# A change to a kernel

A Trainium2 kernel in raw Bass. Each change is traced through the code before it is run; then its result is given, and at the end why.

## The inputs

The reference program's inputs, by name, type and shape:

~~~text
dense_ctx: float32 [512, 16]
ids: int32 [512, 32]
tbl_0: float32 [1250, 32]
tbl_1: float32 [125000, 32]
tbl_2: float32 [125000, 32]
tbl_3: float32 [125000, 32]
tbl_4: float32 [12500, 32]
tbl_5: float32 [12500, 32]
tbl_6: float32 [1250, 32]
tbl_7: float32 [1250, 32]
tbl_8: float32 [125000, 32]
tbl_9: float32 [12500, 32]
tbl_10: float32 [12500, 32]
tbl_11: float32 [125000, 32]
tbl_12: float32 [12500, 32]
tbl_13: float32 [1000, 32]
tbl_14: float32 [125000, 32]
tbl_15: float32 [1000, 32]
tbl_16: float32 [12500, 32]
tbl_17: float32 [125000, 32]
tbl_18: float32 [1000, 32]
tbl_19: float32 [12500, 32]
tbl_20: float32 [1000, 32]
tbl_21: float32 [1000, 32]
tbl_22: float32 [1000, 32]
tbl_23: float32 [1000, 32]
tbl_24: float32 [1250, 32]
tbl_25: float32 [1000, 32]
tbl_26: float32 [1250, 32]
tbl_27: float32 [1000, 32]
tbl_28: float32 [1000, 32]
tbl_29: float32 [1000, 32]
tbl_30: float32 [1250, 32]
tbl_31: float32 [1250, 32]
W_top1: float32 [272, 512]
b_top1: float32 [512]
W_top2: float32 [512, 256]
b_top2: float32 [256]
W_top3: float32 [256, 1]
L0_rec_filter_0: float32 [1, 1024, 128]
L0_rec_filter_1: float32 [1, 4096, 128]
~~~

## The kernel

This version passes the check below.

~~~python
from contextlib import ExitStack
import numpy as np
import concourse.bass as bass
from concourse import mybir
F32 = mybir.dt.float32
F32R = mybir.dt.float32r
I32 = mybir.dt.int32
U32 = mybir.dt.uint32
ALU = mybir.AluOpType
ACT = mybir.ActivationFunctionType
AX = mybir.AxisListType
B, F, D, N, DENSE = 512, 32, 32, 128, 16
TOP1, TOP2 = 512, 256
STACK = 64 + DENSE + 1
TOP_LOADS = 6
P = 128
BT = P // D
GB = 16
DT = P // GB
TILES = B // BT
TG = 4
GROUPS = TILES // TG
COLS = TG * P
KP = 5
SH = P // F
BANK = 512
HB = BANK // N
NK = F // HB
RING = 6
SLOTS = 3
BUFS = 3
LASTK = KP - 1
WHOLE = 1
SPLIT = KP - WHOLE
WARM_UP = 10
FIRST_ROWS = SLOTS * TG
PICKS = {"first": 0, 0: 1, 1: 2, 2: 3, 3: 4, 4: 5}
PICK_ORDER = (4, 0, 1, 2, 3)
W1_LOADS = 4
ACT_BANKS = ((0, 1, 3, 5, 6),) * TG
DVE_BANKS = tuple(tuple(k for k in range(NK) if k not in a) for a in ACT_BANKS)
FOLD = 6
HALVES = 2
def signals(banks, g, u, k):
    if k < 0:
        g, u, k = (g, u - 1, k + NK) if u else (g.plus(-1), TG - 1, k + NK)
    return g.times(sum(map(len, banks)), sum(map(len, banks[:u])) + sum(x <= k for x in banks[u]))
class Group:
    def __init__(self, i, r):
        self.i, self.r = (i if 0 <= r < SLOTS else i + r // SLOTS), r % SLOTS
    def plus(self, n):
        return Group(self.i, self.r + n)
    def times(self, k, add=0):
        return self.i * (SLOTS * k) + (self.r * k + add)
    def uses(self, k):
        return self.i * k + k
def wait(engine, semaphore, value):
    if not isinstance(value, int) or value > 0:
        engine.wait_ge(semaphore, value)
def over_groups(engine, body):
    body(Group(0, 0), 0)
    body(Group(0, 1), 1)
    loops = (GROUPS - 2) // SLOTS - 1
    with engine.Fori(0, loops) as i:
        for r in range(2, 2 + SLOTS):
            body(Group(i, r), None)
    for g in range(2 + SLOTS * loops, GROUPS):
        body(Group(g // SLOTS, g % SLOTS), g)
LAST = Group((GROUPS - 1) // SLOTS, (GROUPS - 1) % SLOTS)
def tower(nc, ids, bounds, copy_of, ones_of_b, picks, table, dense_x, dense_w, w0a, w0b, w1, wt1, wt2, bt2, wt3, y):
    ctx = ExitStack()
    with ctx:
        def sb(name, shape, dt=F32):
            return ctx.enter_context(nc.sbuf_tensor(name, shape, dt))
        def sem(name):
            return ctx.enter_context(nc.semaphore(name))
        et = nc.dram_tensor("et_scratch", [2 * F, B * D], F32, kind="Internal").ap()
        ids_sb = sb("ids_sb", [P, TILES], I32)
        idf = sb("idf", [P, TILES])
        neg = sb("neg", [P, TILES])
        bounds_sb = sb("bounds_sb", [P, 3])
        rows = sb("rows", [P, TILES + TG], U32)
        rows_now = sb("rows_now", [P, SLOTS, TG], U32)
        gat = sb("gat", [P, SLOTS, TG * D])
        es = sb("es", [P, SLOTS, TG, F])
        first = sb("first", [P, COLS])
        second = sb("second", [P, KP, COLS])
        z = sb("z", [P, KP, COLS])
        z_hi = sb("z_hi", [P, KP, COLS], F32R)
        z_lo = sb("z_lo", [P, KP, COLS], F32R)
        copy_sb = sb("copy_sb", [P, 2])
        picks_sb = sb("picks_sb", [P, BT, 2, P + P // 2])
        c_both = sb("c_both", [P, SLOTS, 2 * COLS], F32R)
        w0_sum = sb("w0_sum", [P, KP, N])
        w0_hi = sb("w0_hi", [P, KP, N], F32R)
        w0_lo = sb("w0_lo", [P, KP, N], F32R)
        w1_hi = sb("w1_hi", [P, F, N], F32R)
        w1_lo = sb("w1_lo", [P, F, N], F32R)
        prod = sb("prod", [P, BUFS, F // 2, N, 2])
        csum = sb("csum", [P, SLOTS, N, TG])
        c1_parts = sb("c1_parts", [P, N, TG])
        c1 = sb("c1", [P, SLOTS, N])
        ones_b = sb("ones_b", [P, GB])
        h0 = sb("h0", [P, B])
        dense_x_sb = sb("dense_x_sb", [STACK, B])
        dense_w_sb = sb("dense_w_sb", [STACK, TOP1])
        dense_x_r = sb("dense_x_r", [STACK, B], F32R)
        dense_w_r = sb("dense_w_r", [STACK, TOP1], F32R)
        h0_hi = sb("h0_hi", [P, B], F32R)
        h0_lo = sb("h0_lo", [P, B], F32R)
        h1 = sb("h1", [P, B])
        c1_end = sb("c1_end", [P, TG, N])
        wt1_sb = sb("wt1_sb", [P, 2, TOP1])
        wt1_hi = sb("wt1_hi", [P, 2, TOP1], F32R)
        wt1_lo = sb("wt1_lo", [P, 2, TOP1], F32R)
        wt2_sb = sb("wt2_sb", [P, TOP1 // P, TOP2])
        bt2_sb = sb("bt2_sb", [P, TOP2 // P])
        wt3_sb = sb("wt3_sb", [P, TOP2 // P])
        y_sb = sb("y_sb", [1, B])
        w1_raw, w0_raw = (prod[:, b, :, :, :].rearrange("p a n t -> p (a n t)").rearrange("p (h n) -> p h n", n=N)
                          for b in (2, 1))
        c_hi, c_lo = c_both[:, :, 0:COLS], c_both[:, :, COLS:2 * COLS]
        w0a_sb = w0_raw[:, 0:KP, :]
        w0b_sb = w0_raw[:, KP:2 * KP, :]
        a1_hi, a1_lo = (x[:, 0:TOP1 // P * HB, :].rearrange("p (k h) n -> p k (h n)", h=HB) for x in (w1_hi, w1_lo))
        a2 = second[:, 0:2, :]
        wt2_hi, wt2_lo = (x[:, 0:2, :].rearrange("p a (k n) -> p (a k) n", n=TOP2) for x in (z_hi, z_lo))
        h1_hi, h1_lo = z_hi[:, 3, :], z_lo[:, 3, :]
        ps_y = ctx.enter_context(nc.psum_tensor("ps_y", [P, RING, BANK], F32))
        ps_c = ctx.enter_context(nc.psum_tensor("ps_c", [P, COLS], F32))
        ps_h1 = ctx.enter_context(nc.psum_tensor("ps_h1", [P, B], F32))
        ids_in = sem("ids_in")
        w0_in = sem("w0_in")
        w1_in = [sem(f"w1_in{n}") for n in range(W1_LOADS)]
        top_in = sem("top_in")
        rows_step = sem("rows_step")
        rows_past = sem("rows_past")
        w_ready = sem("w_ready")
        w1_hi_ready = sem("w1_hi_ready")
        w1_lo_ready = sem("w1_lo_ready")
        picks_zeroed = sem("picks_zeroed")
        picks_in = sem("picks_in")
        picked = sem("picked")
        first_copied = sem("first_copied")
        w0_step = sem("w0_step")
        ones_in = sem("ones_in")
        rows_staged = sem("rows_staged")
        pool_passed = sem("pool_passed")
        sp_passed = sem("sp_passed")
        gathered = [sem(f"gathered{s}") for s in range(SLOTS)]
        et_written = sem("et_written")
        pairs_in = [sem(f"pairs_in{k}") for k in range(KP)]
        es_ready = sem("es_ready")
        z_ready = sem("z_ready")
        z_hi_ready = sem("z_hi_ready")
        z_lo_ready = sem("z_lo_ready")
        l0_done = sem("l0_done")
        c_hi_ready = sem("c_hi_ready")
        c_lo_ready = sem("c_lo_ready")
        first_c_hi = sem("first_c_hi")
        first_c_lo = sem("first_c_lo")
        h0_done = sem("h0_done")
        y_ready = sem("y_ready")
        act_scaled = sem("act_scaled")
        dve_scaled = sem("dve_scaled")
        folded = sem("folded")
        reduced = sem("reduced")
        parts_rectified = sem("parts_rectified")
        c1_ready = sem("c1_ready")
        h1_done = sem("h1_done")
        end_rectified = sem("end_rectified")
        h1_hi_ready = sem("h1_hi_ready")
        h1_ready = sem("h1_ready")
        stacked_rest = sem("stacked_rest")
        h1_lo_ready = sem("h1_lo_ready")
        last_h1_lo = sem("last_h1_lo")
        top_hi_ready = sem("top_hi_ready")
        top_lo_ready = sem("top_lo_ready")
        a1_hi_ready = sem("a1_hi_ready")
        a1_lo_ready = sem("a1_lo_ready")
        mm_top = sem("mm_top")
        act_top = sem("act_top")
        y_out = sem("y_out")
        block = ctx.enter_context(nc.Block())
        def buffer_of(g, u):
            return (TG * g.r + u) % BUFS
        def before(g, u, n=1):
            return (g, u - n) if u >= n else (g.plus(-1), u + TG - n)
        def bank_of(g, u, k):
            return (NK * (TG * g.r + u) + k) % RING
        free = [ps_y[:, bank_of(LAST, TG - 1, k), :] for k in range(NK - RING, NK)]
        ps_a1, ps_a2, ps_out = [ps_c[:, :]] + free[:3], free[3:5], free[5]
        early, late = slice(0, GB * (GROUPS - 1)), slice(GB * (GROUPS - 1), B)
        @block.sync
        def _(sp):
            sp.dma_start(ids_sb[:, :], ids).then_inc(ids_in, 16)
            sp.dma_start(bounds_sb[:, :], bounds).then_inc(ids_in, 16)
            def filters(n):
                fields = slice(n * F // W1_LOADS, (n + 1) * F // W1_LOADS)
                sp.dma_start(w1_raw[:, fields, :], w1[:, fields, :]).then_inc(w1_in[n], 16)
            filters(0)
            sp.dma_start(w0a_sb, w0a).then_inc(w0_in, 16)
            sp.dma_start(w0b_sb, w0b).then_inc(w0_in, 16)
            sp.dma_start(copy_sb[:, :], copy_of).then_inc(w0_in, 16)
            sp.wait_ge(picks_zeroed, 1)
            for q in range(BT):
                sp.dma_start(picks_sb[q * F:(q + 1) * F, q, :, :], picks).then_inc(picks_in, 16)
            sp.dma_start(ones_b[:, :], ones_of_b).then_inc(ones_in, 16)
            sp.wait_ge(gathered[0], 16 * TG)
            for n in range(1, W1_LOADS):
                filters(n)
            def stage(g):
                sp.dma_start(rows_now[:, g.r, :], rows[:, bass.ds(g.times(TG), TG)]).then_inc(rows_staged, 16)
            def pairs(g, following=False):
                cols = g.times(COLS)
                sp.wait_ge(gathered[g.r], g.uses(16 * TG))
                sp.sem_inc(sp_passed, 1)
                if following:
                    stage(g.plus(1))
                for copy in range(2):
                    here = et[copy * F:(copy + 1) * F, bass.ds(cols, COLS)].rearrange("f (b c) -> b f c", b=BT)
                    sp.dma_start(here, gat[:, g.r, :]).then_inc(et_written, 16)
                sp.wait_ge(et_written, g.times(32))
                sp.sem_inc(sp_passed, 1)
                wait(sp, z_ready, g.times(KP))
                sp.sem_inc(sp_passed, 1)
                row = B * D
                lead = et[0:1, bass.ds(cols, COLS)]
                def shifted(rows_on, step):
                    return bass.AP(tensor=lead.tensor, offset=lead.offset + rows_on * row,
                                   ap=[[row, F], [step, SH], [1, COLS]])
                sp.dma_start(first[:, :], shifted(0, 0)).then_inc(pairs_in[0], 16)
                for k in range(KP):
                    sp.dma_start(second[:, k, :], shifted(SH * k, row if k < LASTK else 0)).then_inc(pairs_in[k], 16)
            for g in range(1, SLOTS):
                pairs(Group(0, g))
            sp.wait_ge(rows_step, 10)
            sp.wait_ge(rows_past, 1)
            stage(Group(0, SLOTS))
            sp.dma_start(wt1_sb[:, :, :], wt1[0:2 * P, :].rearrange("(k p) n -> p k n", p=P)).then_inc(top_in, 16)
            sp.dma_start(dense_w_sb[:, :], dense_w).then_inc(top_in, 16)
            sp.dma_start(wt2_sb[:, :, :], wt2.rearrange("(k p) n -> p k n", p=P)).then_inc(top_in, 16)
            sp.dma_start(wt3_sb[:, :], wt3).then_inc(top_in, 16)
            sp.dma_start(bt2_sb[:, :], bt2).then_inc(top_in, 16)
            sp.dma_start(dense_x_sb[:, :], dense_x).then_inc(top_in, 16)
            def body(g, number):
                if number is None or number + SLOTS < GROUPS:
                    pairs(g.plus(SLOTS), number is None or number + SLOTS + 1 < GROUPS)
            over_groups(sp, body)
            sp.wait_ge(act_top, 3)
            sp.dma_start(y, y_sb[:, :]).then_inc(y_out, 16)
            sp.wait_ge(y_out, 16)
        @block.gpsimd
        def _(pool):
            def gather(g, tiles):
                if 0 in tiles:
                    pool.wait_ge(es_ready, g.times(1, 1 - SLOTS))
                    wait(pool, et_written, g.times(32, -32 * SLOTS))
                    pool.wait_ge(rows_staged, g.times(16, 16 * (1 - SLOTS)))
                    pool.sem_inc(pool_passed, 1)
                for u in tiles:
                    pool.indirect_dma_start(
                        out=gat[:, g.r, u * D:(u + 1) * D], out_offset=None, in_=table,
                        in_offset=bass.IndirectOffsetOnAxis(ap=rows_now[:, g.r, u:u + 1], axis=0),
                    ).then_inc(gathered[g.r], 16)
            def split_z(g, k):
                pool.wait_ge(z_hi_ready, g.times(SPLIT, k + 1 - WHOLE))
                wait(pool, l0_done, g.times(1))
                nc.gpsimd.tensor_tensor(z_lo[:, k, :], z[:, k, :], z_hi[:, k, :].bitcast(F32),
                                        ALU.subtract).then_inc(z_lo_ready, 1)
            def multiply(g, k):
                pool.wait_ge(pairs_in[k], g.times(32 if k == 0 else 16))
                if k < WHOLE:
                    wait(pool, l0_done, g.times(1))
                else:
                    wait(pool, z_lo_ready, g.times(SPLIT, k + 1 - KP))
                nc.gpsimd.tensor_tensor(z[:, k, :], first[:, :], second[:, k, :], ALU.mult).then_inc(z_ready, 1)
            def fold(g, u):
                last_bank = 2 * FOLD // HB - 1
                pool.wait_ge(act_scaled, signals(ACT_BANKS, g, u, last_bank))
                pool.wait_ge(dve_scaled, signals(DVE_BANKS, g, u, last_bank))
                buf = buffer_of(g, u)
                low, high = prod[:, buf, 0:FOLD // 2, :, :], prod[:, buf, FOLD // 2:FOLD, :, :]
                nc.gpsimd.tensor_tensor(high, high, low, ALU.add).then_inc(folded, 1)
            nc.gpsimd.memset(picks_sb[:, :, :, :], 0.0).then_inc(picks_zeroed, 1)
            pool.wait_ge(rows_step, 5)
            for n in range(FIRST_ROWS):
                pool.indirect_dma_start(
                    out=gat[:, n // TG, n % TG * D:(n % TG + 1) * D], out_offset=None, in_=table,
                    in_offset=bass.IndirectOffsetOnAxis(ap=rows[:, n:n + 1], axis=0),
                ).then_inc(gathered[n // TG], 16)
            Z_AT_FIRST = {0: ((1, 0), (1, 1), (1, 2)), 1: ((1, 3), (1, 4)), 3: ((2, 0),)}
            Z_LO_AT_FIRST = {1: (1,), 2: (2, 3, 4)}
            Z_AT = {0: ((1, 1), (1, 2), (1, 3)), 1: ((1, 4),), 3: ((2, 0),)}
            Z_LO_AT = {1: (1, 2), 2: (3, 4)}
            def body(g, number):
                more = number is None or number + 1 < GROUPS
                for u in range(TG):
                    products = (Z_AT_FIRST if number == 0 else Z_AT).get(u, ())
                    splits = (Z_LO_AT_FIRST if number == 0 else Z_LO_AT).get(u, ()) if more else ()
                    for n in range(max(len(products), len(splits))):
                        if n < len(products) and (number is None or number + products[n][0] < GROUPS):
                            multiply(g.plus(products[n][0]), products[n][1])
                        if n < len(splits):
                            split_z(g.plus(1), splits[n])
                    if u >= 2 and (number is None or number + SLOTS < GROUPS):
                        gather(g.plus(SLOTS), ((0,), (1, 2, 3))[u - 2])
                    fold(g, u)
                    if number == GROUPS - 1 and u < 3:
                        low, whole, high, rounded = remainders[u]
                        pool.wait_ge(top_hi_ready, rounded)
                        nc.gpsimd.tensor_tensor(low, whole, high.bitcast(F32), ALU.subtract).then_inc(top_lo_ready, 1)
            remainders = ((wt1_lo[:, :, :], wt1_sb[:, :, :], wt1_hi[:, :, :], 1), (wt2_lo, wt2_sb[:, :, :], wt2_hi, 4),
                          (h0_lo[:, :], h0[:, :], h0_hi[:, :], 5))
            over_groups(pool, body)
            pool.wait_ge(h1_ready, 1)
            pool.wait_ge(h1_hi_ready, 1)
            nc.gpsimd.tensor_tensor(h1_lo[:, early], h1[:, early], h1_hi[:, early].bitcast(F32),
                                    ALU.subtract).then_inc(h1_lo_ready, 1)
        @block.scalar
        def _(act):
            def split_z(g, k):
                act.wait_ge(z_ready, g.times(KP, k + 1))
                wait(act, l0_done, g.times(1))
                nc.scalar.activation(z_hi[:, k, :], z[:, k, :], ACT.Copy,
                                     scale=copy_sb[:, 0:1] if k == LASTK else 1.0).then_inc(z_hi_ready, 1)
            def rectify_first(tiles, hi_ready):
                act.wait_ge(l0_done, 1)
                cols = slice(tiles.start * P, tiles.stop * P)
                nc.scalar.activation(c_hi[:, 0, cols], ps_c[:, cols], ACT.Relu).then_inc(hi_ready, 1)
            def rectify_hi(g):
                act.wait_ge(l0_done, g.times(1, 1))
                if not isinstance(g.i, int) or g.i > 0:
                    act.wait_ge(h0_done, g.times(1, 1 - SLOTS))
                nc.scalar.activation(c_hi[:, g.r, :], ps_c[:, :], ACT.Relu).then_inc(c_hi_ready, 1)
            def rectify_parts(g):
                act.wait_ge(reduced, g.times(TG * HALVES, TG * HALVES))
                wait(act, c1_ready, g.times(1))
                nc.scalar.activation(c1_parts[:, :, :], csum[:, g.r, :, :], ACT.Relu).then_inc(parts_rectified, 1)
            def round_top(out, whole):
                nc.scalar.activation(out, whole, ACT.Copy).then_inc(top_hi_ready, 1)
            def rectify_end(u):
                act.wait_ge(reduced, LAST.times(TG * HALVES, (u + 1) * HALVES))
                nc.scalar.activation(c1_end[:, u, :], csum[:, LAST.r, :, u], ACT.Relu).then_inc(end_rectified, 1)
            def scale(g, u, k):
                if k == ACT_BANKS[u][0]:
                    if u == 0:
                        act.wait_ge(es_ready, g.times(1, 1))
                    wait(act, reduced, g.times(TG * HALVES, (u + 1 - BUFS) * HALVES))
                act.wait_ge(y_ready, g.times(TG * NK, u * NK + k + 1))
                for j in range(HB):
                    h = HB * k + j
                    last = nc.scalar.activation(prod[:, buffer_of(g, u), h // 2, :, h % 2],
                                                ps_y[:, bank_of(g, u, k), j * N:(j + 1) * N], ACT.Copy,
                                                scale=es[:, g.r, u, h:h + 1])
                last.then_inc(act_scaled, 1)
            def round_w1(banks):
                for k in banks:
                    act.wait_ge(w1_in[k * W1_LOADS // NK], 16)
                    nc.scalar.activation(w1_hi[:, k * HB:(k + 1) * HB, :], w1_raw[:, k * HB:(k + 1) * HB, :],
                                         ACT.Copy).then_inc(w1_hi_ready, 1)
            round_w1((0, 1))
            act.wait_ge(picked, 1)
            nc.scalar.activation(first[:, :], ps_y[:, PICKS["first"], :], ACT.Copy).then_inc(first_copied, 1)
            act.wait_ge(w0_in, 48)
            act.wait_ge(z_ready, 1)
            nc.scalar.activation(z_hi[:, LASTK, :], z[:, LASTK, :], ACT.Copy, scale=copy_sb[:, 0:1]).then_inc(z_hi_ready, SPLIT)
            round_w1((2, 3, 4, 5))
            rectify_first(slice(0, 1), first_c_hi)
            rectify_first(slice(1, TG), c_hi_ready)
            round_w1((6, 7))
            def body(g, number):
                more = number is None or number + 1 < GROUPS
                for u in range(TG):
                    for k in range(NK):
                        if number == 0 and (u, k) == (2, 0):
                            act.wait_ge(w1_lo_ready, NK)
                        if k in ACT_BANKS[u]:
                            scale(g, u, k)
                        for (n, chunk), at in (Z_HI_AT_FIRST if number == 0 else Z_HI_AT).items():
                            if at == (u, k) and (number is None or number + n < GROUPS):
                                split_z(g.plus(n), chunk)
                        if (u, k) == (1, 6) and number != 0:
                            rectify_parts(g.plus(-1))
                        if number == GROUPS - 1 and (u, k) == (0, 4):
                            act.wait_ge(top_in, TOP_LOADS * 16)
                            act.wait_ge(l0_done, GROUPS)
                            round_top(wt1_hi[:, :, :], wt1_sb[:, :, :])
                        if number == GROUPS - 1 and (u, k) == (0, 7):
                            round_top(dense_x_r[:, :], dense_x_sb[:, :])
                        if number == GROUPS - 1 and (u, k) == (1, 2):
                            round_top(dense_w_r[:, :], dense_w_sb[:, :])
                        if number == GROUPS - 1 and (u, k) == (1, 4):
                            round_top(wt2_hi, wt2_sb[:, :, :])
                        if number == GROUPS - 1 and (u, k) == (2, 1):
                            act.wait_ge(h0_done, GROUPS)
                            round_top(h0_hi[:, :], h0[:, :])
                        if number == GROUPS - 1 and (u, k) in ((2, 7), (3, 5)):
                            rectify_end(u - 2)
                        if more and (u, k) == (3, 1):
                            rectify_hi(g.plus(1))
            Z_HI_AT_FIRST = {(1, 1): (0, 5), (1, 2): (0, 7), (1, 3): (1, 1), (1, 4): (1, 5)}
            Z_HI_AT = {(1, 1): (0, 3), (1, 2): (0, 5), (1, 3): (1, 0), (1, 4): (1, 5)}
            over_groups(act, body)
            act.wait_ge(h1_done, GROUPS - 1)
            nc.scalar.activation(h1_hi[:, early], ps_h1[:, early], ACT.Copy).then_inc(h1_hi_ready, 1)
            nc.scalar.activation(h1[:, early], ps_h1[:, early], ACT.Copy).then_inc(h1_ready, 1)
            rectify_end(2)
            rectify_end(3)
            act.wait_ge(h1_done, GROUPS)
            nc.scalar.activation(h1_hi[:, late], ps_h1[:, late], ACT.Copy).then_inc(h1_hi_ready, 1)
            for j in range(TOP1 // P):
                act.wait_ge(mm_top, j + 1)
                nc.scalar.activation(a1_hi[:, j, :], ps_a1[j], ACT.Relu).then_inc(a1_hi_ready, 1)
            for j in range(TOP2 // P):
                act.wait_ge(mm_top, 5 + j)
                nc.scalar.activation(a2[:, j, :], ps_a2[j], ACT.Relu, bias=bt2_sb[:, j:j + 1]).then_inc(act_top, 1)
            act.wait_ge(mm_top, 7)
            nc.scalar.activation(y_sb[:, :], ps_out[0:1, :], ACT.Copy).then_inc(act_top, 1)
        @block.vector
        def _(dve):
            nc.vector.memset(rows[:, TILES:TILES + TG], 0).then_inc(rows_past, 1)
            dve.wait_ge(ids_in, 32)
            for part, at in ((slice(0, FIRST_ROWS), 0), (slice(FIRST_ROWS, TILES), 5)):
                nc.vector.tensor_copy(idf[:, part], ids_sb[:, part]).then_inc(rows_step, 1)
                dve.wait_ge(rows_step, at + 1)
                nc.vector.tensor_scalar(neg[:, part], idf[:, part], 0.0, bounds_sb[:, 1:2], ALU.is_lt,
                                        ALU.mult).then_inc(rows_step, 1)
                dve.wait_ge(rows_step, at + 2)
                nc.vector.tensor_tensor(idf[:, part], idf[:, part], neg[:, part], ALU.add).then_inc(rows_step, 1)
                dve.wait_ge(rows_step, at + 3)
                nc.vector.tensor_scalar(neg[:, part], idf[:, part], 0.0, bounds_sb[:, 0:1], ALU.max,
                                        ALU.min).then_inc(rows_step, 1)
                dve.wait_ge(rows_step, at + 4)
                nc.vector.tensor_scalar(rows[:, part], neg[:, part], bounds_sb[:, 2:3], None, ALU.add).then_inc(rows_step, 1)
            dve.wait_ge(w0_in, 48)
            nc.vector.tensor_tensor(w0_sum[:, :, :], w0a_sb, w0b_sb, ALU.add).then_inc(w0_step, 1)
            dve.wait_ge(w0_step, 1)
            nc.vector.tensor_copy(w0_hi[:, :, :], w0_sum[:, :, :]).then_inc(w0_step, 1)
            dve.wait_ge(w0_step, 2)
            nc.vector.tensor_tensor(w0_lo[:, 0:LASTK, :], w0_sum[:, 0:LASTK, :], w0_hi[:, 0:LASTK, :].bitcast(F32),
                                    ALU.subtract).then_inc(w_ready, 1)
            nc.vector.scalar_tensor_tensor(out=w0_lo[:, LASTK, :], in0=w0_hi[:, LASTK, :].bitcast(F32), scalar=copy_sb[:, 1:2],
                                           in1=w0_sum[:, LASTK, :], op0=ALU.mult, op1=ALU.add).then_inc(w_ready, 1)
            def turn(g):
                dve.wait_ge(gathered[g.r], g.uses(16 * TG))
                nc.vector.transpose(es[:, g.r, :, :], gat[:, g.r, :].rearrange("p (u o d) -> p o u d", u=TG, d=DT)).then_inc(es_ready, 1)
            def multiply_picked(k, place):
                dve.wait_ge(picked, place)
                nc.vector.tensor_tensor(z[:, k, :], first[:, :], ps_y[:, PICKS[k], :], ALU.mult).then_inc(z_ready, 1)
            def rest_first(tiles, lo_ready):
                dve.wait_ge(first_c_hi, 1)
                dve.wait_ge(c_hi_ready, 1)
                cols = slice(tiles.start * P, tiles.stop * P)
                nc.vector.scalar_tensor_tensor(out=c_lo[:, 0, cols], in0=ps_c[:, cols], scalar=0.0,
                                               in1=c_hi[:, 0, cols].bitcast(F32),
                                               op0=ALU.max, op1=ALU.subtract).then_inc(lo_ready, 1)
            def rest_c(g):
                dve.wait_ge(c_hi_ready, g.times(1, 1))
                nc.vector.scalar_tensor_tensor(out=c_lo[:, g.r, :], in0=ps_c[:, :], scalar=0.0, in1=c_hi[:, g.r, :].bitcast(F32),
                                               op0=ALU.max, op1=ALU.subtract).then_inc(c_lo_ready, 1)
            def sum_h0(g):
                dve.wait_ge(c_lo_ready, g.times(1, 1))
                nc.vector.tensor_reduce(
                    h0[:, bass.ds(g.times(GB), GB)],
                    c_both[:, g.r, :].bitcast(F32).rearrange("p (o b d) -> p b o d", b=GB, d=DT),
                    AX.XY, ALU.add).then_inc(h0_done, 1)
            def scale(g, u, k):
                if k == DVE_BANKS[u][0]:
                    if u == 0:
                        dve.wait_ge(es_ready, g.times(1, 1))
                    wait(dve, reduced, g.times(TG * HALVES, (u + 1 - BUFS) * HALVES))
                dve.wait_ge(y_ready, g.times(TG * NK, u * NK + k + 1))
                fields = slice(HB * k, HB * (k + 1))
                pairs = slice(HB // 2 * k, HB // 2 * (k + 1))
                nc.vector.tensor_tensor(
                    prod[:, buffer_of(g, u), pairs, :, :],
                    ps_y[:, bank_of(g, u, k), :].rearrange("p (a n t) -> p a n t", n=N, t=2),
                    es[:, g.r, u, fields].rearrange("p (a t) -> p a t", t=2).unsqueeze(2).to_broadcast([P, HB // 2, N, 2]),
                    ALU.mult).then_inc(dve_scaled, 1)
            def reduce(g, u, half):
                if half == 0:
                    dve.wait_ge(folded, g.times(TG, u + 1))
                    dve.wait_ge(act_scaled, signals(ACT_BANKS, g, u, NK - 1))
                    dve.wait_ge(dve_scaled, signals(DVE_BANKS, g, u, NK - 1))
                maps = slice(half * N // HALVES, (half + 1) * N // HALVES)
                nc.vector.tensor_reduce(csum[:, g.r, maps, u], prod[:, buffer_of(g, u), FOLD // 2:F // 2, maps, :].rearrange("p a n t -> p n a t"),
                                        AX.XY, ALU.add).then_inc(reduced, 1)
            def add_parts(g):
                dve.wait_ge(parts_rectified, g.times(1, 1))
                nc.vector.tensor_reduce(c1[:, g.r, :], c1_parts[:, :, :], AX.X, ALU.add).then_inc(c1_ready, 1)
            def rest_w1(k):
                dve.wait_ge(w1_hi_ready, k + 1)
                part = slice(k * HB, (k + 1) * HB)
                nc.vector.tensor_tensor(w1_lo[:, part, :], w1_raw[:, part, :],
                                        w1_hi[:, part, :].bitcast(F32), ALU.subtract).then_inc(w1_lo_ready, 1)
            rest_w1(0)
            rest_w1(1)
            dve.wait_ge(first_copied, 1)
            for place, k in enumerate(PICK_ORDER):
                multiply_picked(k, place + 2)
                if place in (2, 3):
                    rest_w1(place)
            dve.wait_ge(z_hi_ready, SPLIT)
            nc.vector.tensor_tensor(z_lo[:, LASTK, :], z[:, LASTK, :], z_hi[:, LASTK, :].bitcast(F32),
                                    ALU.subtract).then_inc(z_lo_ready, SPLIT)
            turn(Group(0, 0))
            rest_w1(4)
            rest_w1(5)
            rest_first(slice(0, 1), first_c_lo)
            rest_first(slice(1, TG), c_lo_ready)
            def stack_rest(rounded, whole, at, rows):
                dve.wait_ge(top_hi_ready, at)
                nc.vector.tensor_tensor(rounded[rows, :], whole[rows, :], rounded[rows, :].bitcast(F32),
                                        ALU.subtract).then_inc(stacked_rest, 1)
            def body(g, number):
                more = number is None or number + 1 < GROUPS
                for u in range(TG):
                    for k in range(NK):
                        if number == 0 and u == 0 and k in (0, 3):
                            rest_w1({0: 6, 3: 7}[k])
                        if k in DVE_BANKS[u]:
                            scale(g, u, k)
                        if number == 0 and (u, k) == (1, 2):
                            sum_h0(g)
                        closing = number == GROUPS - 1 and u == 3
                        if k == 2 and closing:
                            reduce(g, 2, 0)
                        elif k == 2 and not (number == 0 and u < 2):
                            reduce(*before(g, u, 2), 1)
                        if (u, k) == (2, 4) and number != 0:
                            add_parts(g.plus(-1))
                        if k == 6 and closing:
                            reduce(g, 2, 1)
                        elif k == 6 and not (number == 0 and u == 0):
                            reduce(*before(g, u), 0)
                        if number == GROUPS - 1 and (u, k) == (2, 7):
                            reduce(g, 1, 1)
                        if number != 0 and (u, k) == (0, 4):
                            sum_h0(g)
                        if number == GROUPS - 1 and (u, k) == (1, 3):
                            stack_rest(dense_x_r, dense_x_sb, 2, slice(32, 32 + DENSE))
                        if number == GROUPS - 1 and (u, k) == (2, 3):
                            stack_rest(dense_w_r, dense_w_sb, 3, slice(64, STACK))
                        if more and (u, k) == (2, 3):
                            turn(g.plus(1))
                        if more and (u, k) == (3, 3):
                            rest_c(g.plus(1))
            over_groups(dve, body)
            for half in range(HALVES):
                reduce(LAST, TG - 1, half)
            dve.wait_ge(h1_hi_ready, 2)
            nc.vector.tensor_tensor(h1_lo[:, late], ps_h1[:, late], h1_hi[:, late].bitcast(F32),
                                    ALU.subtract).then_inc(last_h1_lo, 1)
            for j in range(TOP1 // P):
                dve.wait_ge(a1_hi_ready, j + 1)
                nc.vector.scalar_tensor_tensor(out=a1_lo[:, j, :], in0=ps_a1[j], scalar=0.0, in1=a1_hi[:, j, :].bitcast(F32),
                                               op0=ALU.max, op1=ALU.subtract).then_inc(a1_lo_ready, 1)
        @block.tensor
        def _(pe):
            def layer0(g, k, number=None):
                if k == 0:
                    wait(pe, c_lo_ready, g.times(1))
                if k < WHOLE or (number == 0 and k < LASTK):
                    if number == 0:
                        pe.wait_ge(z_ready, PICK_ORDER.index(k) + 1)
                    else:
                        pe.wait_ge(z_ready, g.times(KP, k + 1))
                    nc.tensor.matmul(ps_c[:, :], w0_sum[:, k, :], z[:, k, :].rearrange("p (b o d) -> p o b d", b=GB, d=DT),
                                     start=(k == 0), stop=False)
                    return
                pe.wait_ge(z_lo_ready, g.times(SPLIT, k + 1 - WHOLE))
                high, low = (x[:, k, :].rearrange("p (b o d) -> p o b d", b=GB, d=DT) for x in (z_hi, z_lo))
                if k == LASTK:
                    nc.tensor.matmul(ps_c[:, :], w0_lo[:, k, :], low, start=False, stop=True).then_inc(l0_done, 1)
                    return
                nc.tensor.matmul(ps_c[:, :], w0_hi[:, k, :], high, start=(k == 0), stop=False)
                nc.tensor.matmul(ps_c[:, :], w0_lo[:, k, :], high, start=False, stop=False)
                nc.tensor.matmul(ps_c[:, :], w0_hi[:, k, :], low, start=False, stop=False)
            def layer1(g, u, k, number, parts=("hi", "lo")):
                if number is None or number > 0 or NK * u + k >= RING:
                    wait(pe, act_scaled, signals(ACT_BANKS, g, u, k - RING))
                    wait(pe, dve_scaled, signals(DVE_BANKS, g, u, k - RING))
                if number == 0 and u == 0:
                    pe.wait_ge(w1_lo_ready, k + 1)
                out = ps_y[:, bank_of(g, u, k), :]
                hi, lo = (x[:, g.r, u * P:(u + 1) * P] for x in (c_hi, c_lo))
                w_hi, w_lo = (x[:, k * HB:(k + 1) * HB, :].rearrange("p h n -> p (h n)") for x in (w1_hi, w1_lo))
                if "hi" in parts:
                    nc.tensor.matmul(out, hi, w_hi, start=True, stop=False)
                    nc.tensor.matmul(out, hi, w_lo, start=False, stop=False)
                if "lo" not in parts:
                    return
                if number == 0 and u == 0 and k == 0:
                    pe.wait_ge(first_c_lo, 1)
                elif k == 0 and u == (1 if number == 0 else 0):
                    pe.wait_ge(c_lo_ready, g.times(1, 1))
                nc.tensor.matmul(out, lo, w_hi, start=False, stop=True).then_inc(y_ready, 1)
            def sum_h1(g):
                pe.wait_ge(c1_ready, g.times(1, 1))
                nc.tensor.matmul(ps_h1[:, bass.ds(g.times(GB), GB)], c1[:, g.r, :], ones_b[:, :],
                                 start=True, stop=True).then_inc(h1_done, 1)
            pe.wait_ge(ones_in, 16)
            pe.wait_ge(w_ready, 2)
            for n in range(WARM_UP):
                nc.tensor.matmul(ps_y[:, 0, :], w0_hi[:, 0, :], w0_hi[:, 0:BANK // N, :].rearrange("p k n -> p (k n)"),
                                 start=True, stop=True)
            pe.wait_ge(picks_in, 16 * BT)
            pe.wait_ge(gathered[0], 16 * TG)
            for load in ("first",) + PICK_ORDER:
                table_of, shift = {"first": (1, 0), LASTK: (1, P // 2)}.get(load) or (0, 16 * load)
                for q in range(BT):
                    last = nc.tensor.matmul(ps_y[:, PICKS[load], q * P:(q + 1) * P], picks_sb[:, q, table_of, shift:shift + P],
                                            gat[:, 0, :], start=True, stop=True)
                last.then_inc(picked, 1)
            for k in range(KP):
                layer0(Group(0, 0), k, 0)
            Z_USED_AT_FIRST = ((1, 1), (1, 6), (2, 2), (2, 5), (2, 7))
            Z_USED_AT = ((0, 6), (1, 6), (2, 1), (2, 4), (2, 6))
            def body(g, number):
                more = number is None or number + 1 < GROUPS
                z_used_at = Z_USED_AT_FIRST if number == 0 else Z_USED_AT
                for u in range(TG):
                    if number == 0 and u == 0:
                        pe.wait_ge(first_c_hi, 1)
                    elif u == (1 if number == 0 else 0):
                        pe.wait_ge(c_hi_ready, g.times(1, 1))
                    for k in range(NK):
                        if number == 0 and u == 0 and k < 2:
                            layer1(g, u, k, number, ("hi",))
                            if k == 1:
                                layer1(g, u, 0, number, ("lo",))
                                layer1(g, u, 1, number, ("lo",))
                        else:
                            layer1(g, u, k, number)
                        if more and (u, k) in z_used_at:
                            layer0(g.plus(1), z_used_at.index((u, k)))
                        if (u, k) == (3, 3) and number != 0:
                            sum_h1(g.plus(-1))
                        if number == GROUPS - 1 and (u, k) == (3, 5):
                            pe.wait_ge(c_lo_ready, GROUPS)
                            pe.wait_ge(top_lo_ready, 3)
                            pe.wait_ge(stacked_rest, 2)
                            top_start(0)
            def top_start(j):
                cols = slice(j * P, (j + 1) * P)
                nc.tensor.matmul(ps_a1[j], dense_w_r[:, cols], dense_x_r[:, :], start=True, stop=False)
                nc.tensor.matmul(ps_a1[j], wt1_hi[:, 0, cols], h0_hi[:, :], start=False, stop=False)
                nc.tensor.matmul(ps_a1[j], wt1_lo[:, 0, cols], h0_hi[:, :], start=False, stop=False)
                nc.tensor.matmul(ps_a1[j], wt1_hi[:, 0, cols], h0_lo[:, :], start=False, stop=False)
            def add_h1(j, columns, weights, values, stop):
                return nc.tensor.matmul(ps_a1[j][:, columns], weights[:, 1, j * P:(j + 1) * P], values[:, columns],
                                        start=False, stop=stop)
            def sum_end(u):
                pe.wait_ge(end_rectified, u + 1)
                return nc.tensor.matmul(ps_h1[:, late], c1_end[:, u, :], ones_b[:, :], start=(u == 0), stop=(u == TG - 1))
            over_groups(pe, body)
            for j in range(1, TOP1 // P):
                pe.wait_ge(act_scaled, signals(ACT_BANKS, LAST, TG - 1, NK - RING + j - 1))
                pe.wait_ge(dve_scaled, signals(DVE_BANKS, LAST, TG - 1, NK - RING + j - 1))
                top_start(j)
            pe.wait_ge(h1_hi_ready, 1)
            for j in range(TOP1 // P):
                add_h1(j, early, wt1_hi, h1_hi, False)
                add_h1(j, early, wt1_lo, h1_hi, False)
            pe.wait_ge(h1_lo_ready, 1)
            for j in range(TOP1 // P):
                add_h1(j, early, wt1_hi, h1_lo, False)
            sum_end(0)
            sum_end(1)
            sum_end(2)
            sum_end(3).then_inc(h1_done, 1)
            pe.wait_ge(h1_hi_ready, 2)
            for j in range(TOP1 // P):
                add_h1(j, late, wt1_hi, h1_hi, False)
                add_h1(j, late, wt1_lo, h1_hi, False)
            pe.wait_ge(last_h1_lo, 1)
            for j in range(TOP1 // P):
                add_h1(j, late, wt1_hi, h1_lo, True).then_inc(mm_top, 1)
            pe.wait_ge(act_scaled, signals(ACT_BANKS, LAST, TG - 1, NK - 1))
            pe.wait_ge(dve_scaled, signals(DVE_BANKS, LAST, TG - 1, NK - 1))
            for k in range(TOP1 // P):
                pe.wait_ge(a1_hi_ready, k + 1)
                for j in range(TOP2 // P):
                    cols = slice(j * P, (j + 1) * P)
                    nc.tensor.matmul(ps_a2[j], wt2_hi[:, k, cols], a1_hi[:, k, :], start=(k == 0), stop=False)
                    nc.tensor.matmul(ps_a2[j], wt2_lo[:, k, cols], a1_hi[:, k, :], start=False, stop=False)
                pe.wait_ge(a1_lo_ready, k + 1)
                for j in range(TOP2 // P):
                    last = nc.tensor.matmul(ps_a2[j], wt2_hi[:, k, j * P:(j + 1) * P], a1_lo[:, k, :],
                                            start=False, stop=(k == TOP1 // P - 1))
                    if k == TOP1 // P - 1:
                        last.then_inc(mm_top, 1)
            for k in range(TOP2 // P):
                pe.wait_ge(act_top, k + 1)
                last = nc.tensor.matmul(ps_out[0:1, :], wt3_sb[:, k:k + 1], a2[:, k, :],
                                        start=(k == 0), stop=(k == TOP2 // P - 1))
            last.then_inc(mm_top, 1)
def filters_by_bank(w1):
    w = w1.reshape(NK, HB, N, N).transpose(2, 0, 1, 3)
    out = np.empty((N, NK, HB * N), w1.dtype)
    for k in range(NK):
        bank = w[:, k]
        if k in DVE_BANKS[0]:
            bank = bank.reshape(N, HB // 2, 2, N).transpose(0, 1, 3, 2)
        out[:, k] = bank.reshape(N, HB * N)
    return out.reshape(N, F, N)
def row_picks():
    step, same = (np.zeros((F, P + P // 2), np.float32) for _ in range(2))
    for p in range(P + P // 2):
        step[(p // SH + p % SH) % F, p] = 1
        same[p // SH % F, p] = 1
    return np.stack([step, same], 1)
def pair_rows():
    a = np.full((F, SH, KP), F * F)
    b = np.full((F, SH, KP), F * F)
    for k in range(KP):
        for s in range(SH):
            dist = SH * k + (s if k < LASTK else 0)
            if k == LASTK and s == SH - 1:
                continue
            for h in range(F):
                m = (h + dist) % F
                if dist < F // 2 or (dist == F // 2 and h < F // 2):
                    a[h, s, k] = F * h + m
                    if dist:
                        b[h, s, k] = F * m + h
    return a.reshape(P, KP), b.reshape(P, KP)
def stacked(rows, last):
    out = np.zeros((STACK, rows.shape[1]), np.float32)
    for at in (0, 32, 64):
        out[at:at + DENSE] = rows
    for at in (0, 64):
        out[at + DENSE] = last
    return out
def kernel(**inputs):
    import concourse.bacc as bacc
    from concourse.bass_utils import run_bass_kernel_spmd
    x = {name: np.asarray(a) for name, a in inputs.items()}
    tables = [x[f"tbl_{f}"] for f in range(F)]
    counts = np.array([t.shape[0] for t in tables])
    bases = np.cumsum(counts) - counts
    rows_a, rows_b = pair_rows()
    w0 = np.concatenate([x["L0_rec_filter_0"][0], np.zeros((1, N), np.float32)])
    arrays = {
        "ids": np.ascontiguousarray(x["ids"].reshape(GROUPS, BT, TG, F).transpose(1, 3, 0, 2).reshape(P, TILES)),
        "bounds": np.tile(np.stack([counts - 1, counts, bases], 1).astype(np.float32), (BT, 1)),
        "copy_of": np.tile(np.array([[0, 0], [1, 0], [0, -1], [0, 0]], np.float32), (F, 1)),
        "ones_of_b": np.kron(np.eye(GB, dtype=np.float32), np.ones((DT, 1), np.float32)),
        "picks": row_picks(),
        "table": np.concatenate(tables),
        "dense_x": stacked(x["dense_ctx"].T, np.ones((1, B), np.float32)),
        "dense_w": stacked(x["W_top1"][2 * P:], x["b_top1"][None, :]),
        "w0a": w0[rows_a],
        "w0b": w0[rows_b],
        "w1": filters_by_bank(x["L0_rec_filter_1"][0]),
        "wt1": x["W_top1"],
        "wt2": x["W_top2"],
        "bt2": np.ascontiguousarray(x["b_top2"].reshape(TOP2 // P, P).T),
        "wt3": np.ascontiguousarray(x["W_top3"].reshape(TOP2 // P, P).T),
    }
    nc = bacc.Bacc("TRN2", target_bir_lowering=False, num_devices=1)
    args = [nc.dram_tensor(n, a.shape, mybir.dt.from_np(a.dtype), kind="ExternalInput").ap() for n, a in arrays.items()]
    y = nc.dram_tensor("y", (1, B), F32, kind="ExternalOutput").ap()
    tower(nc, *args, y)
    r = run_bass_kernel_spmd(nc, [arrays], core_ids=[0])
    return r.results[0]["y"].reshape(B, 1)
~~~

## The check

Each version is built for the chip and then run in the instruction-level simulator with its race detector on. The run must end, and the outputs must be finite and agree with the reference within bounds. A version can fail by a data race, a semaphore race, a deadlock, NaN or inf, wrong values, a read of memory that it has not written, or a refusal by the build. The simulator fills memory that was never written with NaN and refuses most reads of bytes that still belong to an earlier tile. The race detector takes semaphore waits and drains, with what follows from them, as order. Queue order serves between TensorE's matmuls and transposes, except in the row-tile case below; on another engine it does not order a compute instruction's write after an earlier compute instruction's read, whatever the distance. It also counts as data races, when nothing orders them, two engines on one PSUM bank and 32-partition quadrant, reads included; two matmuls from different row tiles of one tiling mode into one bank and quadrant; and two Pool instructions in which different Q7 cores both read or both write the same 16 partitions, the cores being counted from each operand's start partition. A wait on an engine's compute instruction covers its earlier compute instructions. Most reads of SBUF or PSUM bytes last written under another tensor's name are refused, padding included.

## Change 1, to the kernel above

~~~diff
--- before.py
+++ after.py
@@ -30,7 +30,7 @@
 SLOTS = 3
 BUFS = 3
 LASTK = KP - 1
-WHOLE = 1
+WHOLE = 0
 SPLIT = KP - WHOLE
 WARM_UP = 10
 FIRST_ROWS = SLOTS * TG
@@ -270,11 +270,16 @@
                                         ALU.subtract).then_inc(z_lo_ready, 1)
             def multiply(g, k):
                 pool.wait_ge(pairs_in[k], g.times(32 if k == 0 else 16))
-                if k < WHOLE:
+                if k < WHOLE or (isinstance(g.i, int) and g.times(1) == 1):
                     wait(pool, l0_done, g.times(1))
                 else:
                     wait(pool, z_lo_ready, g.times(SPLIT, k + 1 - KP))
                 nc.gpsimd.tensor_tensor(z[:, k, :], first[:, :], second[:, k, :], ALU.mult).then_inc(z_ready, 1)
+            def rectify_parts(g):
+                pool.wait_ge(reduced, g.times(TG * HALVES, TG * HALVES))
+                wait(pool, c1_ready, g.times(1))
+                pool.sem_inc(pool_passed, 1)
+                nc.gpsimd.tensor_scalar(c1_parts[:, :, :], csum[:, g.r, :, :], 0.0, None, ALU.max).then_inc(parts_rectified, 1)
             def fold(g, u):
                 last_bank = 2 * FOLD // HB - 1
                 pool.wait_ge(act_scaled, signals(ACT_BANKS, g, u, last_bank))
@@ -289,10 +294,10 @@
                     out=gat[:, n // TG, n % TG * D:(n % TG + 1) * D], out_offset=None, in_=table,
                     in_offset=bass.IndirectOffsetOnAxis(ap=rows[:, n:n + 1], axis=0),
                 ).then_inc(gathered[n // TG], 16)
-            Z_AT_FIRST = {0: ((1, 0), (1, 1), (1, 2)), 1: ((1, 3), (1, 4)), 3: ((2, 0),)}
-            Z_LO_AT_FIRST = {1: (1,), 2: (2, 3, 4)}
-            Z_AT = {0: ((1, 1), (1, 2), (1, 3)), 1: ((1, 4),), 3: ((2, 0),)}
-            Z_LO_AT = {1: (1, 2), 2: (3, 4)}
+            Z_AT_FIRST = {0: ((1, 0), (1, 1), (1, 2)), 1: ((1, 3), (1, 4)), 3: ((2, 0), (2, 1))}
+            Z_LO_AT_FIRST = {1: (0, 1), 2: (2, 3, 4)}
+            Z_AT = {0: ((1, 2), (1, 3)), 1: ((1, 4),), 3: ((2, 0), (2, 1))}
+            Z_LO_AT = {0: (0, 1), 1: (2, 3), 2: (4,)}
             def body(g, number):
                 more = number is None or number + 1 < GROUPS
                 for u in range(TG):
@@ -304,8 +309,10 @@
                         if n < len(splits):
                             split_z(g.plus(1), splits[n])
                     if u >= 2 and (number is None or number + SLOTS < GROUPS):
-                        gather(g.plus(SLOTS), ((0,), (1, 2, 3))[u - 2])
+                        gather(g.plus(SLOTS), ((0, 1), (2, 3))[u - 2])
                     fold(g, u)
+                    if u == 1 and number != 0:
+                        rectify_parts(g.plus(-1))
                     if number == GROUPS - 1 and u < 3:
                         low, whole, high, rounded = remainders[u]
                         pool.wait_ge(top_hi_ready, rounded)
@@ -333,10 +340,6 @@
                 if not isinstance(g.i, int) or g.i > 0:
                     act.wait_ge(h0_done, g.times(1, 1 - SLOTS))
                 nc.scalar.activation(c_hi[:, g.r, :], ps_c[:, :], ACT.Relu).then_inc(c_hi_ready, 1)
-            def rectify_parts(g):
-                act.wait_ge(reduced, g.times(TG * HALVES, TG * HALVES))
-                wait(act, c1_ready, g.times(1))
-                nc.scalar.activation(c1_parts[:, :, :], csum[:, g.r, :, :], ACT.Relu).then_inc(parts_rectified, 1)
             def round_top(out, whole):
                 nc.scalar.activation(out, whole, ACT.Copy).then_inc(top_hi_ready, 1)
             def rectify_end(u):
@@ -380,8 +383,6 @@
                         for (n, chunk), at in (Z_HI_AT_FIRST if number == 0 else Z_HI_AT).items():
                             if at == (u, k) and (number is None or number + n < GROUPS):
                                 split_z(g.plus(n), chunk)
-                        if (u, k) == (1, 6) and number != 0:
-                            rectify_parts(g.plus(-1))
                         if number == GROUPS - 1 and (u, k) == (0, 4):
                             act.wait_ge(top_in, TOP_LOADS * 16)
                             act.wait_ge(l0_done, GROUPS)
@@ -399,8 +400,8 @@
                             rectify_end(u - 2)
                         if more and (u, k) == (3, 1):
                             rectify_hi(g.plus(1))
-            Z_HI_AT_FIRST = {(1, 1): (0, 5), (1, 2): (0, 7), (1, 3): (1, 1), (1, 4): (1, 5)}
-            Z_HI_AT = {(1, 1): (0, 3), (1, 2): (0, 5), (1, 3): (1, 0), (1, 4): (1, 5)}
+            Z_HI_AT_FIRST = {(1, 0): (0, 3), (1, 1): (0, 5), (1, 2): (0, 7), (1, 3): (1, 1), (1, 4): (1, 5), (2, 0): (3, 4), (2, 1): (3, 7)}
+            Z_HI_AT = {(2, 0): (3, 4), (2, 1): (3, 7), (1, 2): (0, 2), (1, 3): (0, 5), (1, 4): (1, 5)}
             over_groups(act, body)
             act.wait_ge(h1_done, GROUPS - 1)
             nc.scalar.activation(h1_hi[:, early], ps_h1[:, early], ACT.Copy).then_inc(h1_hi_ready, 1)
@@ -615,8 +616,8 @@
                 last.then_inc(picked, 1)
             for k in range(KP):
                 layer0(Group(0, 0), k, 0)
-            Z_USED_AT_FIRST = ((1, 1), (1, 6), (2, 2), (2, 5), (2, 7))
-            Z_USED_AT = ((0, 6), (1, 6), (2, 1), (2, 4), (2, 6))
+            Z_USED_AT_FIRST = ((1, 3), (1, 6), (2, 2), (2, 5), (2, 7))
+            Z_USED_AT = ((1, 1), (1, 4), (2, 1), (2, 4), (2, 6))
             def body(g, number):
                 more = number is None or number + 1 < GROUPS
                 z_used_at = Z_USED_AT_FIRST if number == 0 else Z_USED_AT
~~~

### Trace

1. Hunks in order.
 - `WHOLE` 1 to 0, so `SPLIT` becomes 5. This touches the counts of `z_hi_ready` and `z_lo_ready` and the chunk 0 path in `z_hi`, `z_lo`, `w0_hi`, `w0_lo`, `ps_c`.
 - Pool `multiply` takes the `l0_done` wait for group 1. A Pool `rectify_parts` appears (`csum`, `c1_parts`, `reduced`, `c1_ready`, `pool_passed`, `parts_rectified`).
 - The four Pool schedule tables change.
 - Gather tiles become (0,1) and (2,3). `rectify_parts` is called after `fold` at u == 1.
 - ACT loses `rectify_parts` and its call.
 - The ACT `Z_HI_AT` tables change.
 - The PE `Z_USED_AT` tables change.

2. Start counts. GROUPS is 32. ACT's first chunk increments `z_hi_ready` by `SPLIT` = 5, DVE waits for 5 and increments `z_lo_ready` by 5, and PE for group 0, k=4, waits `g.times(SPLIT, 5)` = 5. Chunks 0 to 3 of group 0 still take `number == 0 and k < LASTK` with fp32 `z`. These agree.

3. Could Pool overwrite `z` while PE reads group 0? Group 0's matmuls read `z[:, 0:4]` directly. `Group(0,1).times(1) == 1`, so all five group 1 products wait `l0_done` 1, which the last matmul of group 0 increments. PE matmuls complete in program order (the Trainium skill, TensorE page), so all five are covered, and so are ACT's and DVE's reads of chunk 4, which precede that matmul. In the loop `g.i` is not an int, and there the group is at least 2. Closed.

4. Later `z` reuse. For group G the wait is 5G + k - 4, which is the count of z_lo(G-1, k). Example G=2, k=0: 6, reached by Pool's split (1,0); k=1: 7. That split read `z` itself and waited `z_hi_ready` 5(G-1)+k+1, so ACT's read is done too. After group 0, PE reads no `z`, since `k < WHOLE` is never true. Body 0 issues splits (1,0),(1,1) at u=1, ahead of (2,0),(2,1) at u=3. Closed.

5. Do the increment orders match the counts? Pool products run (1,0..4),(2,0),(2,1) in body 0, then (2,2),(2,3),(2,4),(3,0),(3,1) in body 1. ACT runs (1,0) at (0,3), (1,1) at (0,5), (1,2) at (0,7), (1,3) at (1,1), (1,4) at (1,5), (2,0) at (3,4), (2,1) at (3,7); then in body 1 chunks 2, 3, 4 at (0,2), (0,5), (1,5). Pool splits run 0,1 | 2,3,4 in body 0 and 0,1 | 2,3 | 4 later. All run in chunk order, so every count names its own chunk. Dict order does not matter, as each place is distinct. DVE's +5 precedes any Pool split through `l0_done` 1. The same semaphore is therefore not met by a wrong increment.

6. Overwriting `z_hi` and `z_lo`. ACT (2,0) in body 0 waits `l0_done` 2, and PE reaches it at (2,7). `z_lo` uses the same wait. At the end `wt2_hi` reuses `z_hi[:, 0:2]`, now live in chunk 0; ACT waits `l0_done` 32 at (0,4) of body 31 before rounding, and Pool's `wt2_lo` waits `top_hi_ready` 4 behind it. Closed.

7. Body 0 for a deadlock. Pool u=0: three products, then fold(0,0), which needs ACT banks 0, 1 and DVE bank 2. ACT waits at (0,3) for z_ready 6, after scaling banks 0 and 1: satisfied. Its waits at (0,5) and (0,7) need products 1 and 2, which precede the fold. ACT at (1,1) needs (1,3), Pool's first work at u=1. Pool then splits (1,0), multiplies (1,4), splits (1,1). ACT at (1,5) needs (1,4), whose Pool predecessor needs only z_hi 6. PE at (1,3) waits z_lo 6 and at (1,6) waits 7; both are in Pool's u=1. PE's (2,2), (2,5), (2,7) use splits 2 to 4 of u=2, after fold(0,1), whose u=1 banks PE has already produced. No cycle.

8. The body 0 tail. ACT at (3,4) waits z_ready 11 and at (3,7) waits 12. Pool u=3 multiplies both before gather and fold. They wait `pairs_in[0]` 64 and `pairs_in[1]` 32; SP's pairs(2) loads wait z_ready 10, reached at Pool u=1. gather(3) at u=2 waits `es_ready` 1 and `rows_staged` 16, staged after pairs(2) on SP. No cycle.

9. A middle body g. PE at (1,1) needs z_lo(g+1,0): Pool u=0, behind product 2, with z_hi from ACT's previous (3,4). PE at (1,4) needs chunk 1, also u=0. PE (2,1) and (2,4) need chunks 2 and 3 from u=1, with z_hi at ACT (0,2) and (0,5). PE (2,6) needs chunk 4, at Pool u=2, which stands behind `rectify_parts`. Does that hold? It waits `reduced` 8g, whose last increment is DVE's reduce of (g-1,3) half 1 at (1,2) of body g. DVE gets there with y banks of u=1 up to 2, which precede PE (2,6). It closes.

10. PSUM: `ps_c`. layer0(g+1,0) now starts at (1,1) and still waits `c_lo_ready` g+1, incremented by DVE after its read, which itself waited `c_hi_ready`. The first group at (1,3) waits 1, the second `rest_first`. Chunk 0 now enters with `start=(k == 0)` on its hi matmul, so the accumulation group opens once. `w0_hi[:, 0]` and `w0_lo[:, 0]` are written by DVE and covered by `w_ready` 2. Three products keep nearly fp32 precision, as for chunks 1 to 3. Closed.

11. The new Pool `rectify_parts`. Operands `c1_parts` and `csum` are both fp32 in SBUF, start at partition 0 and cover 128, so each Q7 core keeps its own partitions; GpSimd touches no PSUM. `csum[:, g.r]` of g-1 is fully written at 8g. `c1_parts` was last read by DVE's add of g-2, and the wait is `c1_ready` g-1; for g-1 = 0 it is an int 0 and skipped, as nothing was read yet. The `sem_inc` after the waits feeds no wait and is harmless.

12. Consumers. DVE add_parts(g-1) at (2,4) waits `parts_rectified` g, now Pool's alone. Pool gives it after fold(g,1), which needs DVE bank 2 of u=1: earlier. DVE's later rewrite of that csum slot in body g+2 follows this wait. In body 31 Pool rectifies group 30 at u=1 once DVE's (1,2) is done; PE's sum_h1(30) at (3,3) waits c1_ready 31. Group 31 goes through ACT's `rectify_end`. Closed.

13. What did ACT's removed waits order? ACT's buffer reuse has its own wait, `reduced` 8g + 2(u-2), and es has `es_ready`. DVE's ordering against ACT has `act_scaled` in `reduce`. Nothing rested on the removed block alone.

14. Gathers. Tile 1 moves into the first call, behind the same waits on `es_ready`, `et_written`, `rows_staged`; four increments of 16 remain per group. pairs(G) still loads only after z_ready 5G, so `first` and `second` are free. In bodies 29, 30 and 31 the guards drop groups 32 and above.

15. Weighing. No fault was found. The riskiest new access is Pool's early product (g+2, 0/1) over `z`, closed by `wait(pool, z_lo_ready, g.times(SPLIT, k + 1 - KP))`, with the group 1 exception closed by `l0_done`. The residual doubt is the builder's acceptance of the Pool `tensor_scalar`. The forecast is a pass.

Verdict before the run: it passes the check (chance of passing: 88 in 100).

### Result

The version passed the check. It also gave the right result on a Trainium2 chip.

## Why change 1 passed

A near version failed with a data race:

~~~text
RaceCondition: Single-core race (core 0)
WRITE(z) without proper synchronization with prior op READ(z) which is PE instruction #35, but this WRITE is only synchronized with PE instructions through #34.
Prior Instruction I-2972 :  PE Matmult wait:S[z_ready]>=2 out=[dt.float32@ps_c_set:[[512, 128], [1, 512]]] in=[dt.float32@z_set:[[2560, 128], [8, 4], [32, 16], [1, 8]], dt.float32@w0_sum_set:[[640, 128], [1, 128]]] start_tensor_calc=True stop_tensor_calc=False tile_size=(128, 128) tile_position=(0, 0) 
[cut]
~~~

From that version to this one:

~~~diff
--- before.py
+++ after.py
@@ -271,5 +271,5 @@
             def multiply(g, k):
                 pool.wait_ge(pairs_in[k], g.times(32 if k == 0 else 16))
-                if k < WHOLE:
+                if k < WHOLE or (isinstance(g.i, int) and g.times(1) == 1):
                     wait(pool, l0_done, g.times(1))
                 else:
~~~

The easiest place to break was Pool's first rewrite of `z`. With `WHOLE = 0` the test `k < WHOLE` never holds, so without the added condition group 1's products take the other branch: `wait(pool, z_lo_ready, g.times(SPLIT, k + 1 - KP))`. For group 1 that value is 5 + k - 4, that is 1 to 5. DVE's single first-chunk subtraction already does `.then_inc(z_lo_ready, SPLIT)`, so all five waits are met by an instruction that, of `z`, read only `z[:, LASTK, :]`. Group 0's chunks 0 to 3 are read by PE straight from `z`, through `number == 0 and k < LASTK`, and that count says nothing about those reads.

The near version differs only in that condition, and its message fits: a write of `z` unordered after a PE matmul that reads `z_set` into `ps_c_set` behind `wait:S[z_ready]>=2`. `PICK_ORDER.index(0) + 1` is 2, so this is group 0, chunk 0; the writer is likely Pool's product (1,0).

Here `g.times(1) == 1` sends group 1 to `l0_done` 1, incremented by the last group 0 matmul. The check states that a wait on an engine's compute instruction covers its earlier compute instructions. From group 2 on, `z` is read only by the two splits, and `z_lo_ready` 5G + k - 4 counts the right one.

The trace in hindsight. The forecast was right. Step 3 decided it: it asked whether Pool could overwrite `z` under group 0's direct reads and closed on the `l0_done` wait. Step 4 rightly saw that from group 2 the count names split (G-1, k). Step 7's Pool order at u=1 is right too: multiply (1,3), split (1,0), multiply (1,4), split (1,1), with "z_hi 6" for the first split. The run settles step 15's doubt about the Pool `tensor_scalar`.

To carry over. When a constant moves a chunk from a direct read of a buffer to a split copy, check the first group apart: a count raised in one lump by another chunk's instruction does not cover readers that still take the buffer directly.
